# A change to a kernel

A Trainium2 kernel in Tile for eight cores. Each change is traced through the code before it is run; then its result is given, and at the end why.

## The inputs

From the reference program:

~~~python
kernel_name = 'mk_adj_resnorm_d1_adj_r2_f5d0a5'
_drawn_inputs = setup_float32
def setup_float32(seed: int=0):
    np.random.seed(seed)
    _w = jnp.asarray
    def _rec_inputs():
        import jax
        import jax.numpy as jnp
        _gk = jax.random.key(0)
        x = 7.22e-05 + 1 * jax.random.normal(jax.random.fold_in(_gk, 1), (8, 2048, 128), jnp.float32)
        _a = jax.random.bernoulli(jax.random.fold_in(_gk, 2), 0.00195312, (2048, 2048))
        _a = jnp.logical_or(_a, jnp.swapaxes(_a, -1, -2))
        _a = jnp.logical_or(_a, jnp.eye(2048, dtype=bool))
        _af = _a.astype(jnp.float32)
        _af = _af * jax.random.uniform(jax.random.fold_in(_gk, 3), (2048, 2048), jnp.float32, 0.05, 0.119748)
        adj = _af
        return (x, adj)
    x, adj = _rec_inputs()
    def _L0_gnn_setup():
        import jax, jax.numpy as jnp
        import numpy as np
        B, N, F_IN, F_OUT = (8, 2048, 128, 128)
        key = jax.random.key(0)
        k1, k2, k3 = jax.random.split(key, 3)
        H = jax.random.normal(k1, (B, N, F_IN), dtype=jnp.float32)
        W = jax.random.normal(k2, (F_IN, F_OUT), dtype=jnp.float32) * (1.0 / np.sqrt(F_IN))
        A = jax.random.normal(k3, (N, N), dtype=jnp.float32) * (1.414 * np.sqrt(2.0 / (N + N)))
        return {'H': H, 'W': W, 'A': A}
    _L0_gnn_all = _L0_gnn_setup()
    _L0_gnn_in = {k: v for k, v in _L0_gnn_all.items() if k in ('W',)}
    del _L0_gnn_all
    return {'x': x, 'adj': adj, 'L0_gnn_W': _L0_gnn_in['W']}
def setup_float32(seed=0):
    import zlib
    import numpy as np
    out = dict(_drawn_inputs(seed))
    spreads = {}
    factors = {}
    for name, (base, spread) in spreads.items():
        noise = np.random.default_rng([zlib.crc32(name.encode()), seed]).standard_normal(out[name].shape)
        drawn = base * np.exp(spread * noise) if base else spread * noise
        out[name] = jnp.asarray(drawn.astype(out[name].dtype))
    for name, factor in factors.items():
        out[name] = (out[name] * factor).astype(out[name].dtype)
    return out
def setup_inputs():
    return {k: jnp.asarray(v).astype(jnp.bfloat16) for k, v in setup_float32(0).items()}
~~~

## The kernel

This version passes the check below.

~~~python
from concourse import bass, mybir
from concourse.libnrt import (
    CoreAddress,
    get_dma_mask_from_physical,
    logical_to_physical_core_id,
)
from concourse.masks import make_identity
BF = mybir.dt.bfloat16
F32 = mybir.dt.float32
ACT = mybir.ActivationFunctionType
ALU = mybir.AluOpType
AX = mybir.AxisListType
ET = mybir.EngineType
P, K, NB, B, F, J = 128, 16, 256, 8, 128, 2
EPS = 1e-5
FMAX = 3.4028234663852886e38
PARTS = [[(0, 4)], [(4, 8), (8, 12), (12, 16)]]
KP = [(c[0][0], c[-1][1]) for c in PARTS]
XG = [[(0, 2), (2, 4), (4, 7)], [(0, 1), (1, 2), (2, 4), (4, 6), (6, 7)]]
ON_ACT = [[0, 1], [4, 5, 6, 8, 9, 10, 12, 13]]
def input_shard_spec():
    return {}
def kernel(tc, ins, outs):
    nc = tc.nc
    x, adj, w = ins["x"], ins["adj"], ins["L0_gnn_W"]
    out = outs[0]
    groups = [list(range(8))]
    sync_dep = mybir.DependencyInfo(mybir.DependencyClass.Sync, mybir.DependencyReason.DATA)
    nosync_dep = mybir.DependencyInfo(mybir.DependencyClass.NoSync, mybir.DependencyReason.DATA)
    with (
        tc.sbuf_pool(name="sb", bufs=1) as sb,
        tc.sbuf_pool(name="wk", bufs=3) as wk,
        tc.psum_pool(name="pz", bufs=1) as pz,
        tc.psum_pool(name="po", bufs=3) as po,
        tc.psum_pool(name="pd", bufs=1) as pd,
    ):
        dall = [sb.tile([P, 8, k1 - k0], F32, name=f"dall{i}") for i, (k0, k1) in enumerate(KP)]
        half = [[0, 1, 2, 3], [4, 5, 6, 7]]
        recv = [[sb.tile([P, 4, J * F], BF, name=f"recv{b}_{h}") for h in range(2)] for b in range(B)]
        with (
            tc.collective(
                replica_groups=groups,
                shared_outs=[d[:] for d in dall] + [r[:] for rr in recv for r in rr],
                sems=3 + B,
            ) as cc,
            tc.manual_schedule(engines={ET.PE}),
        ):
            osem = cc.sems[2:]
            ones = sb.tile([P, NB], BF, name="ones")
            nc.vector.memset(ones[:], 1.0)
            nc.scalar.preload_act_table(ACT.Sqrt)
            def mrows(i):
                return slice(KP[i][0] * P, KP[i][1] * P)
            arow = [[sb.tile([P, (k1 - k0) * P], BF, name=f"arow{i}{j}") for j in range(J)] for i, (k0, k1) in enumerate(KP)]
            acol = [[sb.tile([P, k1 - k0, NB], BF, name=f"acol{k0}") for k0, k1 in ch] for ch in PARTS]
            xown = sb.tile([P, B, J * F], BF, name="xown")
            def load_rows(i, n0):
                for j in range(J):
                    nc.sync.dma_start(out=arow[i][j][:], in_=adj[n0 + j * P : n0 + j * P + P, mrows(i)])
            def load_cols(i, n0):
                kb, ke = KP[i]
                cols = adj[mrows(i), n0 : n0 + NB].rearrange("(p k) n -> p k n", k=ke - kb)
                return [
                    nc.sync.dma_start(out=t[:], in_=cols[:, k0 - kb : k1 - kb]) for (k0, k1), t in zip(PARTS[i], acol[i])
                ]
            xt = [[None] * B for _ in PARTS]
            def load_x(i, b0, b1):
                kb, ke = KP[i]
                t = sb.tile([P, b1 - b0, (ke - kb) * F], BF, name=f"x{i}_{b0}")
                for b in range(b0, b1):
                    xt[i][b] = t[:, b - b0].rearrange("p (k f) -> p k f", f=F)
                return nc.sync.dma_start(
                    out=t[:], in_=x[b0:b1, mrows(i), :].rearrange("b (p k) f -> p b (k f)", k=ke - kb)
                )
            for arm in tc.SwitchCoreId([ET.SP], n=512):
                n0 = (arm.logical % 8) * NB
                load_rows(0, n0)
                load_cols(0, n0)
            load_x(0, *XG[0][0])
            wt = sb.tile([P, F], BF, name="wt")
            late = []
            for arm in tc.SwitchCoreId([ET.SP], n=512):
                n0 = (arm.logical % 8) * NB
                load_rows(1, n0)
                late += load_cols(1, n0)
                late.append(
                    nc.sync.dma_start(
                        out=xown[:],
                        in_=x[:, n0 : n0 + NB, :].rearrange("b (q e) f -> q b (e f)", e=J),
                    )
                )
            nc.sync.dma_start(out=wt[:], in_=w[:, :])
            for b0, b1 in XG[0][1:]:
                load_x(0, b0, b1)
            load_x(1, *XG[1][0])
            later = [load_x(1, b0, b1) for b0, b1 in XG[1][1:]]
            xl = []
            for i in range(len(PARTS)):
                later.append(load_x(i, B - 1, B))
                xl.append(xt[i][B - 1])
            ident = sb.tile([P, P], BF, name="ident")
            make_identity(nc, ident[:])
            def warm(n):
                t = po.tile([P, 512], F32, name="warm", tag="o")
                for _ in range(n):
                    nc.tensor.matmul(
                        t[:, 0:NB], lhsT=ones[:, 0:P], rhs=ones[:], start=True, stop=True, skip_group_check=True
                    )
            dps = pd.tile([P, 512], F32, name="dps")
            zz = [pz.tile([P, 2, NB], F32, name=f"zz{i}") for i in range(4)]
            S, G = [None] * K, [None] * K
            dpart = [sb.tile([P, k1 - k0], F32, name=f"dpart{i}") for i, (k0, k1) in enumerate(KP)]
            def transposes(i):
                kb, ke = KP[i]
                tp = [po.tile([P, 4, NB], BF, name=f"tp{k0}", tag="o") for k0, _ in PARTS[i]]
                for j in range(J):
                    for t, (k0, k1) in zip(tp, PARTS[i]):
                        for k in range(k0, k1):
                            nc.tensor.transpose(
                                t[:, k - k0, j * P : (j + 1) * P], arow[i][j][:, k - kb :: ke - kb], ident[:]
                            )
                return tp
            def symmetric(i, tp):
                kb, ke = KP[i]
                ends = []
                for (k0, k1), t, c in zip(PARTS[i], tp, acol[i]):
                    raw = wk.tile([P, k1 - k0, NB], BF, name="raw")
                    s = sb.tile([P, k1 - k0, NB], BF, name=f"S{k0}")
                    for a in range(0, k1 - k0, 2):
                        add = nc.vector.tensor_tensor(
                            out=raw[:, a : a + 2], in0=t[:, a : a + 2], in1=c[:, a : a + 2], op=ALU.add
                        )
                    for k in range(k0, k1):
                        S[k] = s[:, k - k0]
                        acc = dpart[i][:, k - kb : k - kb + 1]
                        if k in ON_ACT[i]:
                            nc.scalar.activation(out=S[k], in_=raw[:, k - k0], func=ACT.Relu, accum_out=acc)
                        else:
                            last = nc.vector.tensor_scalar(
                                out=S[k], in0=raw[:, k - k0], scalar1=0.0, scalar2=None, op0=ALU.max, op1=ALU.add,
                                accum_out=acc,
                            )
                inc = cc.remote_dma_broadcast_einops(
                    dall[i][:], dpart[i][:], remote_sem=cc.sems[i], repeat="R p f -> S p R f"
                )
                cc.wait_inc(cc.sems[i], inc, acquire=[dall[i][:]])
                return add, last
            def own_sums(i):
                for k in range(*KP[i]):
                    nc.tensor.matmul(
                        dps[:, 0:NB], lhsT=ones[:, 0:P], rhs=S[k], start=k == 0, stop=k == K - 1, skip_group_check=True
                    )
            def scale(i):
                kb, ke = KP[i]
                n = ke - kb
                dg = sb.tile([P, n], F32, name=f"dg{i}")
                nc.vector.tensor_reduce(out=dg[:], in_=dall[i][:].rearrange("p r k -> p k r"), axis=AX.X, op=ALU.add)
                nc.vector.scalar_tensor_tensor(
                    out=dg[:], in0=dg[:], scalar=0.0, in1=dg[:], op0=ALU.is_le, op1=ALU.add
                )
                dr = sb.tile([P, n], F32, name=f"dr{i}")
                nc.scalar.sqrt(dr[:], dg[:])
                dd = sb.tile([P, n], F32, name=f"dd{i}")
                nc.vector.reciprocal(dd[:], dr[:])
                for k in range(kb, ke):
                    G[k] = sb.tile([P, NB], BF, name=f"G{k}")
                    if k % 3 == 2:
                        nc.scalar.activation(out=G[k][:], in_=S[k], func=ACT.Copy, scale=dd[:, k - kb : k - kb + 1])
                    else:
                        nc.vector.tensor_scalar(
                            out=G[k][:], in0=S[k], scalar1=dd[:, k - kb : k - kb + 1], scalar2=None, op0=ALU.mult
                        )
            warm(14)
            tp = transposes(0)
            add0, _ = symmetric(0, tp)
            for ld in late:
                tc.add_manual_dep(ld.ins, add0.ins.name, sync_dep, reason="loads behind the exchange")
            own_sums(0)
            tp = transposes(1)
            scale(0)
            warm(4)
            _, last1 = symmetric(1, tp)
            for ld in later:
                tc.add_manual_dep(ld.ins, last1.ins.name, sync_dep, reason="loads behind the exchange")
            def gemm(i, b, ks=None):
                kb, ke = KP[i]
                z = zz[b % 4][:, b // 4]
                for k in ks or range(kb, ke):
                    nc.tensor.matmul(
                        z, lhsT=xt[i][b][:, k - kb], rhs=G[k][:], start=k == 0 and b < 4, stop=False,
                        skip_group_check=True,
                    )
            for b in range(B - 1):
                gemm(0, b)
            own_sums(1)
            scale(1)
            dn = sb.tile([P, J], F32, name="dn")
            junk = sb.tile([P, P], F32, name="junk")
            for e in range(J):
                dno = nc.vector.scalar_tensor_tensor(
                    out=junk[:], in0=dps[:, e:NB:2], scalar=1.0, in1=ident[:],
                    op0=ALU.mult, op1=ALU.mult, accum_out=dn[:, e : e + 1],
                )
                tc.add_manual_dep(dno.ins, last1.ins.name, nosync_dep, reason="after the exchange's own operand")
            nc.vector.scalar_tensor_tensor(
                out=dn[:], in0=dn[:], scalar=0.0, in1=dn[:], op0=ALU.is_le, op1=ALU.add
            )
            dns = sb.tile([P, J], F32, name="dns")
            nc.scalar.sqrt(dns[:], dn[:])
            epsd = sb.tile([P, J], F32, name="epsd")
            nc.vector.tensor_scalar(out=epsd[:], in0=dn[:], scalar1=EPS, scalar2=None, op0=ALU.mult)
            xs = sb.tile([P, B, J * F], BF, name="xs")
            xs32 = sb.tile([P, B, J * F], F32, name="xs32")
            for e in range(J):
                sl = slice(e * F, (e + 1) * F)
                nc.vector.tensor_scalar(
                    out=xs[:, :, sl], in0=xown[:, :, sl], scalar1=dns[:, e : e + 1], scalar2=-1.0,
                    op0=ALU.mult, op1=ALU.mult,
                )
            for b0, b1 in ((0, 2), (2, B)):
                for e in range(J):
                    sl = slice(e * F, (e + 1) * F)
                    nc.gpsimd.tensor_scalar(
                        out=xs32[:, b0:b1, sl], in0=xown[:, b0:b1, sl], scalar1=dns[:, e : e + 1], scalar2=1.0,
                        op0=ALU.mult, op1=ALU.mult,
                    )
            def ship(b, ob, parts):
                for arm in tc.SwitchCoreId([ET.Pool, ET.SP], n=512):
                    base = arm.logical - arm.logical % 8
                    rank = arm.logical % 8
                    phys0 = logical_to_physical_core_id(base, arm.node_id_4)
                    me = arm.pa.phys % 128
                    h = rank // 4
                    sem = osem[b + (h if b == B - 1 else 0)]
                    for o_ap, r_sl in parts:
                        cc.remote_dma(
                            recv[b][h][:, rank % 4, r_sl], o_ap, remote_sem=sem,
                            pid=CoreAddress.from_physical(phys0).pnc, routing_id=arm.pa.rid,
                            dma_engine_mask=get_dma_mask_from_physical(me, phys0),
                        )
                    if rank == 0:
                        counts = [0, 0]
                        for r_ in range(8):
                            src = logical_to_physical_core_id(base + r_, arm.node_id_4)
                            counts[r_ // 4] += len(parts) * bin(get_dma_mask_from_physical(src, me)).count("1")
                        dst = out[b].rearrange("(h r q e) o -> h q r (e o)", h=2, r=4, e=J)
                        if b == B - 1:
                            for hh in range(2):
                                cc.wait_inc(osem[b + hh], counts[hh], acquire=[recv[b][hh][:]])
                        else:
                            cc.wait_inc(osem[b], sum(counts), acquire=[r[:] for r in recv[b]])
                        for hh in range(2):
                            nc.sync.dma_start(out=dst[hh], in_=recv[b][hh][:])
            def rows(b, y, ycols, es, ob):
                ne = len(es)
                o = po.tile([P, 4, F], F32, name="o", tag="o")
                for i, c in enumerate(ycols):
                    nc.tensor.matmul(o[:, i], lhsT=y[:, c], rhs=wt[:], start=True, stop=True, skip_group_check=True)
                e0, e1 = es[0], es[-1] + 1
                u = wk.tile([P, J, F], F32, name="u")
                nc.vector.scalar_tensor_tensor(
                    out=u[:, 0:ne], in0=o[:, 0:ne], scalar=0.0,
                    in1=xs32[:, b, e0 * F : e1 * F].rearrange("p (e f) -> p e f", f=F),
                    op0=ALU.max, op1=ALU.add,
                )
                st = wk.tile([P, J, 6], F32, name="st")
                mv = wk.tile([P, J, 2], F32, name="mv")
                for i in range(ne):
                    nc.vector.bn_stats(out=st[:, i], in_=u[:, i])
                for i in range(ne):
                    nc.vector.bn_aggr(out=mv[:, i], in_=st[:, i])
                ve = wk.tile([P, J], F32, name="ve")
                nc.vector.tensor_tensor(out=ve[:, 0:ne], in0=mv[:, 0:ne, 1], in1=epsd[:, e0:e1], op=ALU.add)
                sd = wk.tile([P, J], F32, name="sd")
                nc.scalar.sqrt(sd[:, 0:ne], ve[:, 0:ne])
                rs = wk.tile([P, J], F32, name="rs")
                nc.vector.reciprocal(rs[:, 0:ne], sd[:, 0:ne])
                for i in range(ne):
                    nc.vector.tensor_scalar(
                        out=ob[:, i * F : (i + 1) * F], in0=u[:, i], scalar1=mv[:, i, 0:1],
                        scalar2=rs[:, i : i + 1], op0=ALU.subtract, op1=ALU.mult,
                    )
            def finish_batch(b):
                y = wk.tile([P, NB], BF, name="y")
                nc.scalar.mul(y[:], zz[b % 4][:, b // 4], -1.0)
                ob = sb.tile([P, J * F], BF, name=f"ob{b}")
                rows(b, y, [slice(e, NB, 2) for e in range(J)], [0, 1], ob)
                ship(b, ob, [(ob[:], slice(0, J * F))])
            kb, ke = KP[1]
            for b in range(B - 1):
                gemm(1, b, range(kb, kb + 5))
                if b:
                    finish_batch(b - 1)
                gemm(1, b, range(kb + 5, ke))
                for e in range(J):
                    nc.tensor.matmul(
                        zz[b % 4][:, b // 4, e::2], lhsT=xs[:, b, e * F : (e + 1) * F], rhs=ident[:],
                        start=False, stop=e == J - 1, skip_group_check=True,
                    )
            b = B - 1
            parts = []
            def half_gemm(z, e, k0, k1):
                for i, (kb, ke) in enumerate(KP):
                    for k in range(max(k0, kb), min(k1, ke)):
                        nc.tensor.matmul(
                            z, lhsT=xl[i][:, k - kb], rhs=G[k][:, e::2], start=False, stop=k == K - 1,
                            skip_group_check=True,
                        )
            def half_rows(z, e):
                y = wk.tile([P, P], BF, name="yl")
                nc.scalar.mul(y[:], z, -1.0)
                ob = sb.tile([P, F], BF, name=f"obl{e}")
                rows(b, y, [slice(0, P)], [e], ob)
                parts.append((ob[:], slice(e * F, (e + 1) * F)))
            zl = []
            for e in range(J):
                z = po.tile([P, 512], F32, name=f"zl{e}", tag="o")[:, 0:P]
                zl.append(z)
                nc.tensor.matmul(
                    z, lhsT=xs[:, b, e * F : (e + 1) * F], rhs=ident[:], start=True, stop=False,
                    skip_group_check=True,
                )
                half_gemm(z, e, 0, 8)
                if e == 0:
                    finish_batch(b - 1)
                else:
                    half_rows(zl[0], 0)
                half_gemm(z, e, 8, K)
            half_rows(zl[1], 1)
            ship(b, None, parts)
~~~

## The check

Each version is built for the chip and then run in the instruction-level simulator with its race detector on. The run must end, and the outputs must be finite and agree with the reference within bounds. A version can fail by a data race, a semaphore race, a deadlock, NaN or inf, wrong values, a read of memory that it has not written, or a refusal by the build. The simulator fills memory that was never written with NaN and refuses most reads of bytes that still belong to an earlier tile. Tile gives a tile its slot at its first write; tiles of one tag take their slots in the order in which the code first writes them, while other ready work may be reordered; a deadlock over slots is found when the kernel is built.

## Change 1, to the kernel above

~~~diff
--- before.py
+++ after.py
@@ -16,8 +16,8 @@
 FMAX = 3.4028234663852886e38
 PARTS = [[(0, 4)], [(4, 8), (8, 12), (12, 16)]]
 KP = [(c[0][0], c[-1][1]) for c in PARTS]
-XG = [[(0, 2), (2, 4), (4, 7)], [(0, 1), (1, 2), (2, 4), (4, 6), (6, 7)]]
-ON_ACT = [[0, 1], [4, 5, 6, 8, 9, 10, 12, 13]]
+XG = [[(0, 2), (2, 4), (4, 7), (7, 8)], [(0, 1), (1, 2), (2, 4), (4, 6), (6, 8)]]
+ON_ACT = [[0, 1], [4, 5, 8, 9, 12, 13]]
 def input_shard_spec():
     return {}
 def kernel(tc, ins, outs):
@@ -43,7 +43,7 @@
                 shared_outs=[d[:] for d in dall] + [r[:] for rr in recv for r in rr],
                 sems=3 + B,
             ) as cc,
-            tc.manual_schedule(engines={ET.PE}),
+            tc.manual_schedule(engines={ET.PE, ET.SP}),
         ):
             osem = cc.sems[2:]
             ones = sb.tile([P, NB], BF, name="ones")
@@ -64,40 +64,43 @@
                     nc.sync.dma_start(out=t[:], in_=cols[:, k0 - kb : k1 - kb]) for (k0, k1), t in zip(PARTS[i], acol[i])
                 ]
             xt = [[None] * B for _ in PARTS]
-            def load_x(i, b0, b1):
-                kb, ke = KP[i]
-                t = sb.tile([P, b1 - b0, (ke - kb) * F], BF, name=f"x{i}_{b0}")
-                for b in range(b0, b1):
-                    xt[i][b] = t[:, b - b0].rearrange("p (k f) -> p k f", f=F)
+            xg = [[], []]
+            for i, (kb, ke) in enumerate(KP):
+                for b0, b1 in XG[i]:
+                    t = sb.tile([P, b1 - b0, (ke - kb) * F], BF, name=f"x{i}_{b0}")
+                    xg[i].append((t, b0, b1))
+                    for b in range(b0, b1):
+                        xt[i][b] = t[:, b - b0].rearrange("p (k f) -> p k f", f=F)
+            def load_x(i, g):
+                kb, ke = KP[i]
+                t, b0, b1 = xg[i][g]
                 return nc.sync.dma_start(
                     out=t[:], in_=x[b0:b1, mrows(i), :].rearrange("b (p k) f -> p b (k f)", k=ke - kb)
                 )
+            wt = sb.tile([P, F], BF, name="wt")
+            behind0, behind1 = [], []
             for arm in tc.SwitchCoreId([ET.SP], n=512):
                 n0 = (arm.logical % 8) * NB
                 load_rows(0, n0)
                 load_cols(0, n0)
-            load_x(0, *XG[0][0])
-            wt = sb.tile([P, F], BF, name="wt")
-            late = []
+                load_x(0, 0)
+                load_rows(1, n0)
             for arm in tc.SwitchCoreId([ET.SP], n=512):
                 n0 = (arm.logical % 8) * NB
-                load_rows(1, n0)
-                late += load_cols(1, n0)
-                late.append(
-                    nc.sync.dma_start(
-                        out=xown[:],
-                        in_=x[:, n0 : n0 + NB, :].rearrange("b (q e) f -> q b (e f)", e=J),
-                    )
-                )
-            nc.sync.dma_start(out=wt[:], in_=w[:, :])
-            for b0, b1 in XG[0][1:]:
-                load_x(0, b0, b1)
-            load_x(1, *XG[1][0])
-            later = [load_x(1, b0, b1) for b0, b1 in XG[1][1:]]
-            xl = []
-            for i in range(len(PARTS)):
-                later.append(load_x(i, B - 1, B))
-                xl.append(xt[i][B - 1])
+                behind0 += load_cols(1, n0)
+                load_x(0, 1)
+                load_x(0, 2)
+                nc.sync.dma_start(out=wt[:], in_=w[:, :])
+            for arm in tc.SwitchCoreId([ET.SP], n=512):
+                n0 = (arm.logical % 8) * NB
+                behind1.append(load_x(1, 0))
+                nc.sync.dma_start(
+                    out=xown[:],
+                    in_=x[:, n0 : n0 + NB, :].rearrange("b (q e) f -> q b (e f)", e=J),
+                )
+            for g in range(1, len(XG[1])):
+                load_x(1, g)
+            load_x(0, len(XG[0]) - 1)
             ident = sb.tile([P, P], BF, name="ident")
             make_identity(nc, ident[:])
             def warm(n):
@@ -120,48 +123,47 @@
                                 t[:, k - k0, j * P : (j + 1) * P], arow[i][j][:, k - kb :: ke - kb], ident[:]
                             )
                 return tp
-            def symmetric(i, tp):
-                kb, ke = KP[i]
-                ends = []
-                for (k0, k1), t, c in zip(PARTS[i], tp, acol[i]):
-                    raw = wk.tile([P, k1 - k0, NB], BF, name="raw")
-                    s = sb.tile([P, k1 - k0, NB], BF, name=f"S{k0}")
-                    for a in range(0, k1 - k0, 2):
-                        add = nc.vector.tensor_tensor(
-                            out=raw[:, a : a + 2], in0=t[:, a : a + 2], in1=c[:, a : a + 2], op=ALU.add
+            def add_half(t, c, raw, a):
+                return nc.vector.tensor_tensor(
+                    out=raw[:, a : a + 2], in0=t[:, a : a + 2], in1=c[:, a : a + 2], op=ALU.add
+                )
+            def relu_sums(i, k0, k1, raw):
+                s = sb.tile([P, k1 - k0, NB], BF, name=f"S{k0}")
+                for k in range(k0, k1):
+                    S[k] = s[:, k - k0]
+                    acc = dpart[i][:, k - KP[i][0] : k - KP[i][0] + 1]
+                    if k in ON_ACT[i]:
+                        nc.scalar.activation(out=S[k], in_=raw[:, k - k0], func=ACT.Relu, accum_out=acc)
+                    else:
+                        nc.vector.tensor_scalar(
+                            out=S[k], in0=raw[:, k - k0], scalar1=0.0, scalar2=None, op0=ALU.max, op1=ALU.add,
+                            accum_out=acc,
                         )
-                    for k in range(k0, k1):
-                        S[k] = s[:, k - k0]
-                        acc = dpart[i][:, k - kb : k - kb + 1]
-                        if k in ON_ACT[i]:
-                            nc.scalar.activation(out=S[k], in_=raw[:, k - k0], func=ACT.Relu, accum_out=acc)
-                        else:
-                            last = nc.vector.tensor_scalar(
-                                out=S[k], in0=raw[:, k - k0], scalar1=0.0, scalar2=None, op0=ALU.max, op1=ALU.add,
-                                accum_out=acc,
-                            )
+            def new_raw():
+                return wk.tile([P, 4, NB], BF, name="raw")
+            def exchange(i):
                 inc = cc.remote_dma_broadcast_einops(
                     dall[i][:], dpart[i][:], remote_sem=cc.sems[i], repeat="R p f -> S p R f"
                 )
                 cc.wait_inc(cc.sems[i], inc, acquire=[dall[i][:]])
-                return add, last
-            def own_sums(i):
-                for k in range(*KP[i]):
+            def own_sums(k0, k1):
+                for k in range(k0, k1):
                     nc.tensor.matmul(
                         dps[:, 0:NB], lhsT=ones[:, 0:P], rhs=S[k], start=k == 0, stop=k == K - 1, skip_group_check=True
                     )
-            def scale(i):
-                kb, ke = KP[i]
-                n = ke - kb
-                dg = sb.tile([P, n], F32, name=f"dg{i}")
+            dgs = [sb.tile([P, ke - kb], F32, name=f"dg{i}") for i, (kb, ke) in enumerate(KP)]
+            dds = [sb.tile([P, ke - kb], F32, name=f"dd{i}") for i, (kb, ke) in enumerate(KP)]
+            def scale_root(i):
+                dg = dgs[i]
                 nc.vector.tensor_reduce(out=dg[:], in_=dall[i][:].rearrange("p r k -> p k r"), axis=AX.X, op=ALU.add)
                 nc.vector.scalar_tensor_tensor(
                     out=dg[:], in0=dg[:], scalar=0.0, in1=dg[:], op0=ALU.is_le, op1=ALU.add
                 )
-                dr = sb.tile([P, n], F32, name=f"dr{i}")
-                nc.scalar.sqrt(dr[:], dg[:])
-                dd = sb.tile([P, n], F32, name=f"dd{i}")
-                nc.vector.reciprocal(dd[:], dr[:])
+                nc.scalar.sqrt(dg[:], dg[:])
+            def scale(i):
+                kb, ke = KP[i]
+                dd = dds[i]
+                nc.vector.reciprocal(dd[:], dgs[i][:])
                 for k in range(kb, ke):
                     G[k] = sb.tile([P, NB], BF, name=f"G{k}")
                     if k % 3 == 2:
@@ -170,18 +172,6 @@
                         nc.vector.tensor_scalar(
                             out=G[k][:], in0=S[k], scalar1=dd[:, k - kb : k - kb + 1], scalar2=None, op0=ALU.mult
                         )
-            warm(14)
-            tp = transposes(0)
-            add0, _ = symmetric(0, tp)
-            for ld in late:
-                tc.add_manual_dep(ld.ins, add0.ins.name, sync_dep, reason="loads behind the exchange")
-            own_sums(0)
-            tp = transposes(1)
-            scale(0)
-            warm(4)
-            _, last1 = symmetric(1, tp)
-            for ld in later:
-                tc.add_manual_dep(ld.ins, last1.ins.name, sync_dep, reason="loads behind the exchange")
             def gemm(i, b, ks=None):
                 kb, ke = KP[i]
                 z = zz[b % 4][:, b // 4]
@@ -190,33 +180,62 @@
                         z, lhsT=xt[i][b][:, k - kb], rhs=G[k][:], start=k == 0 and b < 4, stop=False,
                         skip_group_check=True,
                     )
-            for b in range(B - 1):
-                gemm(0, b)
-            own_sums(1)
-            scale(1)
-            dn = sb.tile([P, J], F32, name="dn")
-            junk = sb.tile([P, P], F32, name="junk")
-            for e in range(J):
-                dno = nc.vector.scalar_tensor_tensor(
-                    out=junk[:], in0=dps[:, e:NB:2], scalar=1.0, in1=ident[:],
-                    op0=ALU.mult, op1=ALU.mult, accum_out=dn[:, e : e + 1],
-                )
-                tc.add_manual_dep(dno.ins, last1.ins.name, nosync_dep, reason="after the exchange's own operand")
-            nc.vector.scalar_tensor_tensor(
-                out=dn[:], in0=dn[:], scalar=0.0, in1=dn[:], op0=ALU.is_le, op1=ALU.add
-            )
-            dns = sb.tile([P, J], F32, name="dns")
-            nc.scalar.sqrt(dns[:], dn[:])
-            epsd = sb.tile([P, J], F32, name="epsd")
-            nc.vector.tensor_scalar(out=epsd[:], in0=dn[:], scalar1=EPS, scalar2=None, op0=ALU.mult)
-            xs = sb.tile([P, B, J * F], BF, name="xs")
+            with tc.manual_schedule(engines={ET.DVE, ET.Activation}):
+                warm(14)
+                tp0 = transposes(0)
+                raw = new_raw()
+                add_half(tp0[0], acol[0][0], raw, 0)
+                gate = add_half(tp0[0], acol[0][0], raw, 2)
+                for ld in behind0:
+                    tc.add_manual_dep(ld.ins, gate.ins.name, sync_dep, reason="loads behind the exchange")
+                relu_sums(0, 0, 4, raw)
+                exchange(0)
+                own_sums(0, 4)
+                tp1 = transposes(1)
+                scale_root(0)
+                raws = [new_raw() for _ in tp1]
+                add_half(tp1[0], acol[1][0], raws[0], 0)
+                scale(0)
+                for b in range(3):
+                    gemm(0, b)
+                add_half(tp1[0], acol[1][0], raws[0], 2)
+                relu_sums(1, 4, 8, raws[0])
+                add_half(tp1[1], acol[1][1], raws[1], 0)
+                add_half(tp1[1], acol[1][1], raws[1], 2)
+                relu_sums(1, 8, 12, raws[1])
+                gate = add_half(tp1[2], acol[1][2], raws[2], 0)
+                for ld in behind1:
+                    tc.add_manual_dep(ld.ins, gate.ins.name, sync_dep, reason="loads behind the exchange")
+                add_half(tp1[2], acol[1][2], raws[2], 2)
+                relu_sums(1, 12, 16, raws[2])
+                exchange(1)
+                own_sums(4, K)
+                for b in range(3, B - 1):
+                    gemm(0, b)
+                scale_root(1)
+                dn = sb.tile([P, J], F32, name="dn")
+                junk = sb.tile([P, P], F32, name="junk")
+                for e in range(J):
+                    nc.vector.scalar_tensor_tensor(
+                        out=junk[:], in0=dps[:, e:NB:2], scalar=1.0, in1=ident[:],
+                        op0=ALU.mult, op1=ALU.mult, accum_out=dn[:, e : e + 1],
+                    )
+                scale(1)
+                nc.vector.scalar_tensor_tensor(
+                    out=dn[:], in0=dn[:], scalar=0.0, in1=dn[:], op0=ALU.is_le, op1=ALU.add
+                )
+                dns = sb.tile([P, J], F32, name="dns")
+                nc.scalar.sqrt(dns[:], dn[:])
+                epsd = sb.tile([P, J], F32, name="epsd")
+                nc.vector.tensor_scalar(out=epsd[:], in0=dn[:], scalar1=EPS, scalar2=None, op0=ALU.mult)
+                xs = sb.tile([P, B, J * F], BF, name="xs")
+                for e in range(J):
+                    sl = slice(e * F, (e + 1) * F)
+                    nc.vector.tensor_scalar(
+                        out=xs[:, :, sl], in0=xown[:, :, sl], scalar1=dns[:, e : e + 1], scalar2=-1.0,
+                        op0=ALU.mult, op1=ALU.mult,
+                    )
             xs32 = sb.tile([P, B, J * F], F32, name="xs32")
-            for e in range(J):
-                sl = slice(e * F, (e + 1) * F)
-                nc.vector.tensor_scalar(
-                    out=xs[:, :, sl], in0=xown[:, :, sl], scalar1=dns[:, e : e + 1], scalar2=-1.0,
-                    op0=ALU.mult, op1=ALU.mult,
-                )
             for b0, b1 in ((0, 2), (2, B)):
                 for e in range(J):
                     sl = slice(e * F, (e + 1) * F)
@@ -303,7 +322,7 @@
                 for i, (kb, ke) in enumerate(KP):
                     for k in range(max(k0, kb), min(k1, ke)):
                         nc.tensor.matmul(
-                            z, lhsT=xl[i][:, k - kb], rhs=G[k][:, e::2], start=False, stop=k == K - 1,
+                            z, lhsT=xt[i][B - 1][:, k - kb], rhs=G[k][:, e::2], start=False, stop=k == K - 1,
                             skip_group_check=True,
                         )
             def half_rows(z, e):
~~~

### Trace

1. The hunks in order:
   - Constants: `XG` gains `(7, 8)` for part 0 and `(6, 8)` for part 1. `ON_ACT[1]` loses 6 and 10.
   - `manual_schedule` now takes PE and SP.
   - Loads: the x tiles are made ahead in `xg`; `load_x(i, g)` only starts the DMA. Three SP switches hold most of the loads, with lists `behind0` and `behind1`.
   - `symmetric` becomes `add_half`, `relu_sums`, `new_raw` and `exchange`. `own_sums` takes a k range.
   - `scale` is split into `scale_root` and `scale`, with `dgs`, `dds` and the root in place; `dr` is gone.
   - The main sequence sits in an inner manual schedule of DVE and Activation. `warm(4)` and the NoSync dependencies go.
   - `half_gemm` reads `xt[i][B - 1]` instead of `xl[i]`.

2. Is every x batch loaded under the name that is read? Part 0 has groups 0..3: batches 0-1, 2-3, 4-6, 7. The calls are `load_x(0, 0)`, `(0, 1)`, `(0, 2)` and `load_x(0, len(XG[0]) - 1)`, which is group 3. Part 1 has five groups: `load_x(1, 0)` and `range(1, 5)`. Both parts cover 0..7 once. `xt[1][7]` is slice 1 of the tile `x1_6`, and `xt[0][7]` is `x0_7`; these replace `xl`. Total x bytes do not change: 8·16·128·2 = 32 KiB per partition.

3. Do all k values get sums? `k in ON_ACT[1]` sends 4, 5, 8, 9, 12, 13 to Activation and 6, 7, 10, 11, 14, 15 to DVE. Part 0 sends 0, 1 and 2, 3. The column is `k - KP[i][0]`, so 0..3 and 0..11 are each written once before `exchange(i)` reads `dpart[i]`.

4. The `raw` slots: three buffers, four tiles. Part 0's raw takes the first slot, `raws[0]` the second, `raws[1]` the third. `raws[2]` reuses the first. Its previous readers are `relu_sums(0, 0, 4, raw)`, which stand far earlier in both the DVE and Activation orders. The three `new_raw()` calls occur before any write, but slots are taken at first writes, and those come as 0, 1, 2. `raws[0]` is written in two halves around `scale(0)`, and `relu_sums(1, 4, 8, raws[0])` follows both halves.

5. PSUM tag `o`, three banks: `warm`, then `tp0`, then three `tp1` tiles. Each transposed tile is 4·256·2 = 2048 bytes. `tp1[0]` takes the third bank, `tp1[1]` the bank of `warm`, and `tp1[2]` the bank of `tp0`. The last needs both `add_half(tp0[0], ...)`, which precede `scale_root(0)` on DVE and do not need `transposes(1)`. No cycle. With 4 banks of `zz` and 1 of `dps`, the total is 8. Later `o` and `zl` tiles follow the `tp1` releases, whose readers are DVE adds before `exchange(1)`.

6. Accumulation. `own_sums(0, 4)` starts at k=0 and `own_sums(4, K)` stops at 15, in `dps` alone. The `zz` order is now b=0,1,2 and later 3..6. For bank 0, b=0 has the start flag and b=4 comes after it without one. The Trainium skill's PSUM page says the first flag clears bits over the whole bank, and a later group in other columns finds them clear and overwrites. Batch 4 occupies columns 256-511, so it overwrites stale data first and then adds. No second start hits a bank with an open group.

7. Can the fixed orders of PE, DVE, Activation and SP wait on each other?
   - SP: rows 0, columns 0, x(0,0), rows 1; then columns 1 behind gate 0, x(0,1), x(0,2), `wt`; then x(1,0) behind gate 1, `xown`, the rest.
   - Gate 0 needs `tp0`, `acol[0][0]`: both come from the first SP block and PE.
   - DVE then reaches `scale_root(0)`, waiting on the first exchange, and `add_half(tp1[0], ...)`, needing columns 1, which only gate 0 holds.
   - PE: `own_sums(0, 4)` needs S 0..3; `transposes(1)` needs rows 1, ungated. `gemm(0, b)` for b=0..2 needs `scale(0)` and x(0,1): available before gate 1.
   - Gate 1 reads `tp1[2]` and `acol[1][2]`, both in place. Nothing it needs comes from the third SP block.
   - PE b=3..6 needs x(0,1), x(0,2). `junk` needs `own_sums(4, K)`, which sits before those gemms. `xs` needs `xown`, which is released after gate 1.

8. A question remains for the exchange. DVE holds gate 1 behind `scale_root(0)`, which needs the acquire of `dall[0]`. If `exchange(0)` or its `wait_inc` ran on SP, it would stand after x(1,0) in SP order, and x(1,0) waits for gate 1: a cycle. The printed `cc` calls do not name an engine. `ship` switches on Pool and SP, and `nc.sync.dma_start` alone explains SP there, so the printed lines do not place the wait on SP. This stays a risk.

9. Operands and removed waits. `nc.scalar.sqrt(dg[:], dg[:])` is fp32 in SBUF, elementwise in place; `reciprocal(dd[:], dgs[i][:])` follows by data dependence. The removed NoSync edges ordered `junk` after `last1`; the DVE program order puts `junk` after `exchange(1)`'s operands. `xown` loses its explicit edge, which guarded timing, since no earlier writer of its bytes exists. Gpsimd's `xs32` still reads `xown` and `dns` through tracked accesses, and the DVE `xs` only reads the same source.

10. Shipping. `ship` is unchanged: `osem[b + h]` for the last batch and counts by mask. Under fixed SP order the output DMAs follow b=0..7, and all SP loads precede them in the code. The loads need only gates 0 and 1, neither of which depends on a ship, so the queue drains.

11. Weighing: slots, banks, indices and accumulation close. The riskiest new access is `load_x(1, 0)` behind gate 1 on an ordered SP queue; what closes its data side is that `add_half(tp1[2], acol[1][2], raws[2], 0)` reads only loads issued earlier. The remaining danger is a deadlock if the exchange wait lives on SP, which no printed line shows. The forecast is a pass.

Verdict before the run: it passes the check (chance of passing: 64 in 100).

### Result

The version passed the check.

## Why change 1 passed

A near version deadlocked:

~~~text
concourse.bass_interp.DeadlockException: Deadlock detected!
Core 0, ins I-154, BassTileSwitchBlock from kernel.py::82 deadlocked waiting for instruction I-7372, InstTensorTensor from kernel.py::123 to complete in instruction I-154
Core 0, ins I-154, BassTileSwitchBlock from kernel.py::82 deadlocked waiting for instruction I-7452, InstTensorTensor from kernel.py::123 to complete in instruction I-154
Core 0, ins I-7323, InstDMACopy from kernel.py::77 deadlocked waiting for instruction I-154, BassTileSwitchBlock from kernel.py::82 to start in instruction I-7323
[cut]
~~~

From that version to this one:

~~~diff
--- before.py
+++ after.py
@@ -86,8 +86,12 @@
                 load_x(0, 0)
                 load_rows(1, n0)
-                behind0 += load_cols(1, n0)[0:1]
+            for arm in tc.SwitchCoreId([ET.SP], n=512):
+                n0 = (arm.logical % 8) * NB
+                behind0 += load_cols(1, n0)
                 load_x(0, 1)
                 load_x(0, 2)
                 nc.sync.dma_start(out=wt[:], in_=w[:, :])
+            for arm in tc.SwitchCoreId([ET.SP], n=512):
+                n0 = (arm.logical % 8) * NB
                 behind1.append(load_x(1, 0))
                 nc.sync.dma_start(
~~~

The switch over SP is where this could most easily have broken. In the near version, one switch held `load_rows(0, n0)`, `load_cols(0, n0)`, `load_rows(1, n0)` and also the gated loads in `behind0` and `behind1`.

The message gives the rule: `BassTileSwitchBlock` I-154, not a single load inside it, waits for I-7372 and I-7452, both `InstTensorTensor`. I-7323, an `InstDMACopy`, waits for I-154 "to start". A dependency on one load inside a switch therefore holds the whole switch.

The two adds are the two `gate` adds: nothing used the tiles these loads write before, so the `add_manual_dep` calls are the only edges from such an add to a load in the switch. The first reads `tp0[0]`, transposed from `arow[0]`, and `acol[0][0]`. Both are loaded inside the block that waits for that add, so neither can begin.

The changed line `behind0 += load_cols(1, n0)` gates all three column loads where the near version gated one, so it removes no wait. The two added `for arm in tc.SwitchCoreId([ET.SP], n=512):` lines break the circle:

- The first block has no gated load and supplies the first gate.
- The second block waits for the first gate and brings `load_cols(1, n0)`, `load_x(0, 1)` and `load_x(0, 2)`.
- The third waits for `add_half(tp1[2], acol[1][2], raws[2], 0)`. Every load that this add and the DVE and PE work ahead of it need comes from the first two blocks; `load_x(1, 0)` and `xown` are used only later.

On a chip. No chip run of this version is shown, and a pass in the simulator leaves that open.

The trace in hindsight. Step 7 decided it: it checked each gate against the SP blocks and found that "both come from the first SP block and PE" for gate 0, and that nothing gate 1 needs comes from the third. It never stated that a switch waits as a unit, the rule that makes the three-way split essential.

Step 8 rested on what the printed lines do not show. Which engine issues the broadcast is not printed, and the pass shows only that it closed no cycle. The doubt about the wait is now settled: `cc.wait_inc` by default executes nothing and holds no engine, SP included. This core's later accesses to the `acquire=` buffer wait, here the read of `dall[i]` in `scale_root`. The pass agrees with the slot and queue orders closed in steps 4, 5 and 10.

To carry over. When loads inside a switch are given dependencies on later compute, treat the whole switch as waiting for every one of them, and check that no such compute needs, even through a chain, a load from that same switch or a later one on the ordered queue.
